# A change to a kernel

A Trainium2 kernel in Tile. Each change is traced through the code before it is run; then its result is given, and at the end why.

## The inputs

From the reference program:

~~~python
kernel_name = 'mk_adaln_d2_jaxref_r8_9d8ab7'
~~~

The reference program's inputs, by name, type and shape:

~~~text
L0_attn_x: float32 [8, 512, 128]
L0_attn_ln1_w: float32 [128]
L0_attn_ln1_b: float32 [128]
L0_attn_ln2_w: float32 [128]
L0_attn_ln2_b: float32 [128]
L0_attn_q_w: float32 [128, 128]
L0_attn_q_b: float32 [128]
L0_attn_k_w: float32 [128, 128]
L0_attn_k_b: float32 [128]
L0_attn_v_w: float32 [128, 128]
L0_attn_v_b: float32 [128]
L0_attn_o_w: float32 [128, 128]
L0_attn_o_b: float32 [128]
L0_attn_in_proj_w: float32 [128, 512]
L0_attn_conv_w: float32 [256, 4]
L0_attn_conv_b: float32 [256]
L0_attn_x_proj_w: float32 [256, 40]
L0_attn_dt_w: float32 [8, 256]
L0_attn_dt_b: float32 [256]
L0_attn_A_log: float32 [256, 16]
L0_attn_D_param: float32 [256]
L0_attn_ssm_out_w: float32 [256, 128]
L0_attn_mix_weight: float32 [128]
L0_attn_ffn_w1: float32 [128, 512]
L0_attn_ffn_b1: float32 [512]
L0_attn_ffn_w2: float32 [512, 128]
L0_attn_ffn_b2: float32 [128]
L0_ffn_Wr1: float32 [128, 32]
L0_ffn_br1: float32 [32]
L0_ffn_Wr2: float32 [32, 8]
L0_ffn_br2: float32 [8]
L0_ffn_Ws1: float32 [128, 512]
L0_ffn_bs1: float32 [512]
L0_ffn_Ws2: float32 [512, 128]
L0_ffn_bs2: float32 [128]
L0_ffn_We1: float32 [8, 128, 512]
L0_ffn_be1: float32 [8, 512]
L0_ffn_We2: float32 [8, 512, 128]
L0_ffn_be2: float32 [8, 128]
L0_c: float32 [8, 128]
L0_wmod: float32 [128, 768]
L1_attn_Wq: float32 [128, 128]
L1_attn_bq: float32 [128]
L1_attn_Wk: float32 [128, 128]
L1_attn_bk: float32 [128]
L1_attn_Wv: float32 [128, 128]
L1_attn_bv: float32 [128]
L1_ffn_W_r: float32 [128, 128]
L1_ffn_W_k: float32 [128, 128]
L1_ffn_W_v: float32 [128, 128]
L1_ffn_mu_r: float32 [128]
L1_ffn_mu_k: float32 [128]
L1_c: float32 [8, 128]
L1_wmod: float32 [128, 768]
~~~

## The kernel

This version passes the check below.

~~~python
from contextlib import ExitStack
from itertools import chain
import concourse.bass as bass
import concourse.tile as tile
from concourse import mybir
from concourse._compat import with_exitstack
F32 = mybir.dt.float32
BF16 = mybir.dt.bfloat16
U32 = mybir.dt.uint32
AF = mybir.ActivationFunctionType
ALU = mybir.AluOpType
AX = mybir.AxisListType
PSUM = bass.MemoryType.PSUM
DRAM = bass.MemoryType.DRAM
P = 128
NB = 8
T = 512
NTT = T // P
C = 128
NH, HD = 16, 8
NG = NH // 4
HV = HD + 1
DI, DS, DC, DR = 256, 16, 4, 8
NDI = DI // P
NE = 8
FF = 512
NFF = FF // P
H1, D1 = 8, 16
PADS = 65 - NB
NEG = -1.0e30
EPS = 1e-5
MIX, REST = range(2)
_VEC = [
    ("ln1_w", 1), ("ln1_b", 1), ("ln2_w", 1), ("ln2_b", 1), ("q_b", NG), ("k_b", NG),
    ("o_b", 1), ("conv_w", NDI * DC), ("conv_b", NDI), ("dt_b", NDI), ("A_log", NDI * DS),
    ("D", NDI), ("mix", 1), ("ffn_b1", NFF), ("ffn_b2", 1), ("br1", 1),
    ("b1", (NE + 1) * NFF), ("b2", NE + 1), ("mu_r", 1), ("mu_k", 1),
]
_WA = [
    ("q", NG * P), ("k", NG * P), ("v", NH * HV), ("o", NG * C), ("in", 2 * DI),
    ("xp", NDI * 80), ("so", NDI * C), ("f1", FF), ("f2", NFF * C), ("r1", 32),
]
_WB = [("qkv", 3 * C), ("r", C), ("k", C), ("v", C)]
_ROW = [("v_b", NH * HV), ("br2", NE), ("qkv_b", 3 * C)]
_CONST = [
    ("ident", P), ("mean", P), ("den", 4), ("iota", NE),
]
_MASK = [("mask", P), ("maskT", P)]
def _cols(spec):
    at, out = 0, {}
    for name, n in spec:
        out[name] = (at, at + n)
        at += n
    return out, at
VEC, NVEC = _cols(_VEC)
WA, NWA = _cols(_WA)
WB, NWB = _cols(_WB)
ROW, NROW = _cols(_ROW)
CST, NCST = _cols(_CONST)
MSK, NMSK = _cols(_MASK)
@with_exitstack
def kernel_body(
    ctx: ExitStack,
    tc: tile.TileContext,
    x: bass.AP,
    cT: bass.AP,
    wmod: bass.AP,
    wa: bass.AP,
    wb: bass.AP,
    w1: bass.AP,
    w2: bass.AP,
    dtw: bass.AP,
    wr2: bass.AP,
    vec: bass.AP,
    row: bass.AP,
    cst: bass.AP,
    msk: bass.AP,
    out: bass.AP,
):
    nc = tc.nc
    const = ctx.enter_context(tc.tile_pool(name="const", bufs=1))
    pmm = ctx.enter_context(tc.tile_pool(name="pmm", bufs=3, space=PSUM))
    dram = ctx.enter_context(tc.tile_pool(name="dram", bufs=2, space=DRAM))
    io = ctx.enter_context(tc.tile_pool(name="io", bufs=1))
    lnp = ctx.enter_context(tc.tile_pool(name="lnp", bufs=1))
    cst_sb = const.tile([P, NCST], F32, name="cst_sb")
    nc.sync.dma_start(out=cst_sb, in_=cst)
    vec_sb = const.tile([P, NVEC], F32, name="vec_sb")
    nc.scalar.dma_start(out=vec_sb, in_=vec)
    wa_sb = const.tile([P, NWA], F32, name="wa_sb")
    nc.scalar.dma_start(out=wa_sb, in_=wa)
    dtw_sb = const.tile([DR, DI], F32, name="dtw_sb")
    nc.gpsimd.dma_start(out=dtw_sb, in_=dtw)
    wr2_sb = const.tile([32, NE], F32, name="wr2_sb")
    nc.gpsimd.dma_start(out=wr2_sb, in_=wr2)
    row_sb = const.tile([P, NROW], F32, name="row_sb")
    nc.gpsimd.dma_start(out=row_sb, in_=row.partition_broadcast(P))
    def cv(name, j=0, n=1):
        a, _ = VEC[name]
        return vec_sb[:, a + j : a + j + n]
    def cw(name):
        a, b = WA[name]
        return wa_sb[:, a:b]
    def cc(name):
        a, b = CST[name]
        return cst_sb[:, a:b]
    def crow(name):
        a, b = ROW[name]
        return row_sb[:, a:b]
    ident = cc("ident")
    mean_w = cc("mean")
    den_w = cc("den")
    iota8 = cc("iota")
    ident_b = const.tile([P, P], BF16, name="ident_b")
    nc.vector.tensor_copy(ident_b, ident)
    masks_b = const.tile([P, NMSK], BF16, name="masks_b")
    mask_b, maskT_b = (masks_b[:, a:b] for a, b in (MSK["mask"], MSK["maskT"]))
    own = const.tile([P, NG + NDI * DS + 10], F32, name="own")
    qb_s = own[:, 10 : 10 + NG]
    A_sb = own[:, 10 + NG :].rearrange("p (c n) -> p c n", c=NDI)
    alpha, beta, ob_a = (own[:, k : k + 1] for k in range(1, 4))
    omu = own[:, 4:6]
    mhalf = own[:, 6:10]
    nc.gpsimd.memset(mhalf, -0.5)
    xT = const.tile([P, NB, T], F32, name="xT")
    def mm_tile(name):
        return pmm.tile([P, 512], F32, tag="mm", name=name)
    mods = []
    with tc.tile_pool(name="modp", bufs=1) as modp:
        msk_sb = modp.tile([P, NMSK], F32, name="msk_sb")
        nc.gpsimd.dma_start(out=msk_sb, in_=msk)
        nc.vector.tensor_copy(masks_b, msk_sb)
        for l in range(2):
            wm = modp.tile([P, 6, C], F32, name=f"wm{l}")
            nc.sync.dma_start(out=wm, in_=wmod[l].rearrange("p (j c) -> p j c", j=6))
            ct = modp.tile([P, NB], F32, name=f"ct{l}")
            nc.sync.dma_start(out=ct, in_=cT[l])
            st = modp.tile([P, NB], F32, name=f"st{l}")
            nc.scalar.activation(st, ct, AF.Silu)
            ps = mm_tile(f"modps{l}")
            for j in range(6):
                nc.tensor.matmul(
                    ps[:, j * NB : (j + 1) * NB], lhsT=wm[:, j, :], rhs=st, start=True, stop=True
                )
            md = const.tile([P, 6, NB], F32, name=f"mod{l}")
            nc.vector.tensor_copy(md.rearrange("p j b -> p (j b)"), ps[:, : 6 * NB])
            for j in (1, 4):
                nc.vector.tensor_scalar(md[:, j, :], md[:, j, :], 1.0, None, ALU.add)
            for j in (2, 5):
                sg = modp.tile([P, NB], F32, name=f"sg{l}_{j}")
                nc.vector.tensor_scalar(sg, md[:, j, :], 0.0, 2.0, ALU.is_ge, ALU.mult)
                ab = modp.tile([P, NB], F32, name=f"ab{l}_{j}")
                nc.scalar.activation(ab, md[:, j, :], AF.Abs)
                nc.vector.tensor_scalar(ab, ab, 0.25, None, ALU.max)
                nc.vector.scalar_tensor_tensor(
                    md[:, j, :], sg, -1.0, ab, op0=ALU.add, op1=ALU.mult
                )
            mods.append(md)
    def mod(l, j, b):
        return mods[l][:, j, b : b + 1]
    qscale = float(HD) ** -0.5
    nc.vector.tensor_scalar(qb_s, cv("q_b", 0, NG), qscale, None, ALU.mult)
    nc.scalar.activation(
        A_sb.rearrange("p c n -> p (c n)"), cv("A_log", 0, NDI * DS), AF.Exp
    )
    nc.vector.tensor_scalar(A_sb, A_sb, -1.0, None, ALU.mult)
    nc.scalar.activation(alpha, cv("mix"), AF.Sigmoid)
    nc.vector.tensor_scalar(beta, alpha, -1.0, 1.0, ALU.mult, ALU.add)
    nc.vector.tensor_mul(ob_a, alpha, cv("o_b"))
    nc.vector.tensor_scalar(omu[:, 0:1], cv("mu_r"), -1.0, 1.0, ALU.mult, ALU.add)
    nc.vector.tensor_scalar(omu[:, 1:2], cv("mu_k"), -1.0, 1.0, ALU.mult, ALU.add)
    def weave(*parts):
        live = []
        for k, (pieces, whole, begin, end) in enumerate(parts):
            live.append([begin, k, iter(pieces), (end - begin) / whole])
        while live:
            part = min(live)
            cost = next(part[2], None)
            if cost is None:
                live.remove(part)
            else:
                part[0] += cost * part[3]
    marks = []
    def mark(ins):
        marks[:] = [ins.ins]
    def paced(pieces):
        pieces, cost = iter(pieces), 0.0
        while cost is not None:
            if marks:
                with tc.issue_after(marks[0]):
                    cost = next(pieces, None)
            else:
                cost = next(pieces, None)
            if cost is not None:
                yield cost
    def alone(*parts):
        for _ in chain(*parts):
            pass
    def layernorm(dst, src, scale, bias, name, lane, cost=0.9):
        mps = mm_tile(f"{name}_m")
        nc.tensor.matmul(mps, lhsT=mean_w, rhs=src, start=True, stop=True)
        d = lnp.tile([P, T], F32, tag=f"ln_d{lane}", name=f"{name}_d")
        nc.vector.tensor_sub(d, src, mps)
        yield cost
        sq = lnp.tile([P, T], F32, tag=f"ln_s{lane}", name=f"{name}_s")
        nc.scalar.activation(sq, d, AF.Square)
        yield cost
        vps = mm_tile(f"{name}_v")
        for j in range(NTT):
            nc.tensor.matmul(
                vps[:, j : j + 1],
                lhsT=sq[:, j * P : (j + 1) * P],
                rhs=mean_w[:, 0:1],
                start=True,
                stop=True,
            )
        sd = lnp.tile([P, NTT], F32, tag=f"ln_r{lane}", name=f"{name}_r")
        nc.vector.tensor_scalar(sd, vps[:, :NTT], EPS, None, ALU.add)
        nc.gpsimd.tensor_tensor(sd, sd, mhalf, ALU.pow)
        yield cost
        rps = mm_tile(f"{name}_rb")
        for j in range(NTT):
            nc.tensor.matmul(
                rps[:, j * P : (j + 1) * P],
                lhsT=sd[:, j : j + 1].to_broadcast([P, P]),
                rhs=ident,
                start=True,
                stop=True,
            )
        nc.vector.tensor_mul(d, d, rps)
        yield cost
        if len(dst.shape) == 3:
            d = d.rearrange("p (a b) -> p a b", a=dst.shape[1])
        nc.scalar.activation(dst, d, AF.Identity, bias=bias, scale=scale)
        yield cost
    U = T // NB
    wb_sb = const.tile([P, NWB], F32, name="wb_sb")
    at2 = []
    def cwb(name):
        lo, hi = WB[name]
        return wb_sb[:, lo:hi]
    def attention2(sp, at, nb=1):
        hT = at.tile([P, NB, 2, U], F32, tag="pr", name=f"hT{sp}", bufs=2)
        for k in range(2):
            b = 2 * sp + k
            yield from layernorm(
                hT[:, :, k, :], xT[:, b, :], mod(1, 1, b), mod(1, 0, b), f"lnc{b}", MIX
            )
        qkv = at.tile([P, NB, 3, C], F32, tag="qkv", name=f"qkv{sp}", bufs=1)
        for i in range(NB):
            ps = mm_tile(f"qkv{sp}_{i}")
            nc.tensor.matmul(
                ps[:, : 3 * C],
                lhsT=hT[:, i, :, :].rearrange("p s u -> p (s u)"),
                rhs=cwb("qkv"),
                start=True,
                stop=True,
            )
            nc.vector.tensor_add(
                qkv[:, i, :, :].rearrange("p k c -> p (k c)"), ps[:, : 3 * C], crow("qkv_b")
            )
            yield 0.7
        yield from paced(attended(sp, at, nb, qkv))
    def attended(sp, at, nb, qkv):
        sc = at.tile([P, NB, NB, H1], F32, tag="sc", name=f"sc{sp}", bufs=1)
        def summed(last):
            i, pr = last
            nc.vector.tensor_reduce(
                sc[:, i, :, :].rearrange("p j h -> p (j h)"),
                pr.rearrange("p j (h d) -> p (j h) d", d=D1),
                AX.X,
                ALU.add,
            )
        last = None
        for i in range(NB):
            pr = at.tile([P, NB, C], F32, tag="pr", name=f"pr{sp}_{i}", bufs=2)
            nc.gpsimd.tensor_mul(
                pr, qkv[:, :, 1, :], qkv[:, i, 0, :].unsqueeze(1).to_broadcast([P, NB, C])
            )
            if last:
                summed(last)
            last = i, pr
            yield 0.5
        summed(last)
        scale = float(D1) ** -0.5
        s3 = [P, NB, NB, H1]
        mx = at.tile([P, NB, H1], F32, tag="mx", name=f"mx{sp}", bufs=1)
        nc.vector.tensor_reduce(mx, sc.rearrange("p i j h -> p i h j"), AX.X, ALU.max)
        nc.vector.tensor_scalar(mx, mx, 0.0, None, ALU.max)
        nc.vector.tensor_sub(sc, sc, mx.unsqueeze(2).to_broadcast(s3))
        yield 0.5
        yield 0.5
        nc.scalar.activation(sc, sc, AF.Exp, scale=scale)
        nc.scalar.activation(mx, mx, AF.Exp, scale=-scale)
        sm = at.tile([P, NB, H1], F32, tag="sm", name=f"sm{sp}", bufs=1)
        nc.vector.tensor_reduce(sm, sc.rearrange("p i j h -> p i h j"), AX.X, ALU.add)
        nc.vector.scalar_tensor_tensor(
            sm, mx, float(PADS), sm, op0=ALU.mult, op1=ALU.add
        )
        nc.vector.reciprocal(sm, sm)
        nc.vector.tensor_mul(sc, sc, sm.unsqueeze(2).to_broadcast(s3))
        kept = dram.tile([P, NB, C], F32, tag=f"ao{sp}", name=f"kept{sp}", bufs=1)
        def gathered(last):
            i, pr = last
            ao = at.tile([P, C], F32, tag="ao", name=f"ao1_{sp}_{i}", bufs=2)
            nc.vector.tensor_reduce(ao, pr.rearrange("p j c -> p c j"), AX.X, ALU.add)
            nc.sync.dma_start(out=kept[:, i, :], in_=ao)
        last = None
        for i in range(NB):
            pr = at.tile([P, NB, C], F32, tag="pr", name=f"pv{sp}_{i}", bufs=2)
            s4 = [P, NB, H1, D1]
            nc.gpsimd.tensor_mul(
                pr.rearrange("p j (h d) -> p j h d", d=D1),
                qkv[:, :, 2, :].rearrange("p j (h d) -> p j h d", d=D1),
                sc[:, i, :, :].unsqueeze(3).to_broadcast(s4),
            )
            if last:
                gathered(last)
            last = i, pr
            yield 0.5
        gathered(last)
        at2.append(kept)
    def load_x(b):
        xin = io.tile([P, NTT, C], F32, tag="xio", name=f"xin{b}")
        nc.sync.dma_start(out=xin, in_=x[b].rearrange("(j p) c -> p j c", p=P))
        ps = mm_tile(f"xT{b}")
        for j in range(NTT):
            nc.tensor.transpose(ps[:, j * P : (j + 1) * P], xin[:, j, :], ident)
        nc.scalar.copy(xT[:, b, :], ps)
    with ExitStack() as l0:
        psc = l0.enter_context(tc.tile_pool(name="psc", bufs=2, space=PSUM))
        pacc = l0.enter_context(tc.tile_pool(name="pacc", bufs=1, space=PSUM))
        act = l0.enter_context(tc.tile_pool(name="act", bufs=1))
        ssm = l0.enter_context(tc.tile_pool(name="ssm", bufs=2))
        wk = l0.enter_context(tc.tile_pool(name="wk", bufs=2))
        a2 = l0.enter_context(tc.tile_pool(name="a2", bufs=2))
        mpad = const.tile([P, NTT, 4, 32], F32, name="mpad")
        nc.gpsimd.memset(mpad, 0.0)
        def quadrant(i):
            return slice(32 * i, 32 * i + 32)
        def attention(b):
            h, xn = ready[b]
            va = act.tile([P, NTT, NH * HV + 32 - HV], F32, tag="va", name=f"va{b}", bufs=2)
            nc.gpsimd.memset(va[:, :, NH * HV :], 0.0)
            for j0 in range(0, NTT, 2):
                ps = mm_tile(f"v{b}_{j0}")
                for j in range(2):
                    nc.tensor.matmul(
                        ps[:, j * NH * HV : (j + 1) * NH * HV],
                        lhsT=xn[:, (j0 + j) * P : (j0 + j + 1) * P],
                        rhs=cw("v"),
                        start=True,
                        stop=True,
                    )
                nc.vector.tensor_add(
                    va[:, j0 : j0 + 2, : NH * HV],
                    ps[:, : 2 * NH * HV].rearrange("p (j c) -> p j c", j=2),
                    crow("v_b").unsqueeze(1).to_broadcast([P, 2, NH * HV]),
                )
                yield 0.6
            qTs, kTs, sums, avs = {}, {}, {}, {}
            def projections(g):
                ps = mm_tile(f"q{b}_{g}")
                nc.tensor.matmul(
                    ps, lhsT=cw("q")[:, g * P : (g + 1) * P], rhs=xn, start=True, stop=True
                )
                qT = act.tile([P, T], F32, tag="qT", name=f"qT{b}_{g}", bufs=2)
                nc.scalar.activation(qT, ps, AF.Identity, bias=qb_s[:, g : g + 1], scale=qscale)
                yield 0.9
                ps = mm_tile(f"k{b}_{g}")
                nc.tensor.matmul(
                    ps, lhsT=cw("k")[:, g * P : (g + 1) * P], rhs=xn, start=True, stop=True
                )
                kT = act.tile([P, T], F32, tag="kT", name=f"kT{b}_{g}", bufs=2)
                mark(nc.vector.tensor_scalar(kT, ps, cv("k_b", g), None, ALU.add))
                qTs[g], kTs[g] = qT, kT
                yield 0.9
            def products(name, n, d, mask, lhs, rhs):
                tiles = [
                    psc.tile([P, 2, 512], F32, tag="sc", name=f"{name}_{pr}") for pr in range(2)
                ]
                for i in range(4):
                    nc.tensor.matmul(
                        tiles[i // 2][:, i % 2, :n],
                        lhsT=lhs[quadrant(i)],
                        rhs=rhs[quadrant(i)],
                        start=True,
                        stop=False,
                    )
                for i in range(4):
                    nc.tensor.matmul(
                        tiles[i // 2][:, i % 2, d : d + P],
                        lhsT=ident_b,
                        rhs=mask,
                        start=False,
                        stop=True,
                    )
                return tiles
            def maxima(g, qi):
                qT, kT = qTs[g], kTs[g]
                n = (qi + 1) * P
                tiles = products(
                    f"s{b}_{g}_{qi}", n, qi * P, mask_b, qT[:, qi * P : n], kT[:, :n]
                )
                for pr in range(2):
                    mark(
                        nc.vector.tensor_reduce(
                            mpad[:, qi, 2 * pr : 2 * pr + 2, HD : HD + 1],
                            tiles[pr][:, :, :n],
                            AX.X,
                            ALU.max,
                            negate=True,
                        )
                    )
                yield 0.6 + 0.25 * (qi + 1)
            def shifts(g):
                ps = mm_tile(f"mT{b}_{g}")
                for qi in range(NTT):
                    nc.tensor.transpose(
                        ps[:, qi * P : (qi + 1) * P],
                        mpad[:, qi, :, :].rearrange("p i d -> p (i d)"),
                        ident,
                    )
                mark(nc.vector.tensor_add(qTs[g], qTs[g], ps))
                avs[g] = pacc.tile([P, T], F32, tag="acc", name=f"av{b}_{g}")
                yield 1.2
            exs = {}
            def exponentials(g, kj):
                qT, kT = qTs[g], kTs[g]
                n = T - kj * P
                tiles = products(
                    f"e{b}_{g}_{kj}", n, 0, maskT_b, kT[:, kj * P : (kj + 1) * P], qT[:, kj * P :]
                )
                ex = []
                for pr in range(2):
                    t = wk.tile([P, 2, T], F32, tag="ex", name=f"ex{b}_{g}_{kj}_{pr}")
                    nc.scalar.activation(t[:, :, :n], tiles[pr][:, :, :n], AF.Exp)
                    ex.append(t)
                exs[g, kj] = ex
                yield 0.6 + 0.25 * (NTT - kj)
            def values(g, kj):
                ex = exs.pop((g, kj))
                n = T - kj * P
                for i in range(4):
                    c0 = (4 * g + i) * HV
                    nc.tensor.matmul(
                        avs[g][quadrant(i), kj * P :],
                        lhsT=va[:, kj, c0 : c0 + 32],
                        rhs=ex[i // 2][:, i % 2, :n],
                        start=(kj == 0),
                        stop=(kj == NTT - 1),
                    )
                if kj == NTT - 1:
                    a = act.tile([P, T], F32, tag="at", name=f"at{b}_{g}", bufs=2)
                    nc.scalar.copy(a, avs.pop(g))
                    sums[g] = a
            def projected(g):
                a = sums.pop(g)
                dps = mm_tile(f"den{b}_{g}")
                for j in range(NTT):
                    nc.tensor.matmul(
                        dps[:, 4 * j : 4 * j + 4],
                        lhsT=a[:, j * P : (j + 1) * P],
                        rhs=den_w,
                        start=True,
                        stop=True,
                    )
                rd = wk.tile([P, NTT * 4], F32, tag="rd", name=f"rd{b}_{g}")
                nc.vector.reciprocal(rd, dps[:, : NTT * 4])
                yield 0.9
                rps = mm_tile(f"rb{b}_{g}")
                for j in range(NTT):
                    for i in range(4):
                        nc.tensor.matmul(
                            rps[quadrant(i), j * P : (j + 1) * P],
                            lhsT=rd[:, 4 * j + i : 4 * j + i + 1].to_broadcast([P, 32]),
                            rhs=ident,
                            start=True,
                            stop=True,
                        )
                mark(nc.vector.tensor_mul(a, a, rps))
                yield 0.9
                ps = mm_tile(f"ao{b}_{g}")
                nc.tensor.matmul(
                    ps, lhsT=cw("o")[:, g * C : (g + 1) * C], rhs=a, start=True, stop=True
                )
                if g == 0:
                    ao = wk.tile([P, T], F32, tag="th", name=f"ao_sb{b}")
                    nc.scalar.activation(ao, ps, AF.Identity, bias=ob_a, scale=alpha)
                    nc.gpsimd.tensor_add(h, h, ao)
                else:
                    nc.vector.scalar_tensor_tensor(h, ps, alpha, h, op0=ALU.mult, op1=ALU.add)
                yield 0.9
            yield from projections(0)
            for qi in range(NTT):
                yield from maxima(0, qi)
            for g in range(NG):
                yield from shifts(g)
                others = chain(
                    projections(g + 1) if g + 1 < NG else (), projected(g - 1) if g else ()
                )
                for k in range(NTT):
                    yield from exponentials(g, k)
                    next(others, None)
                    if g + 1 < NG and k:
                        alone(maxima(g + 1, k - 1))
                    values(g, k)
                    yield 0.6 + 0.25 * k
                    next(others, None)
                alone(others)
                if g + 1 < NG:
                    yield from maxima(g + 1, NTT - 1)
            yield from projected(NG - 1)
        def ssm_inputs(b, xn):
            xc, zs = [], []
            for c in range(NDI):
                ps = mm_tile(f"xs{b}_{c}")
                nc.tensor.matmul(
                    ps, lhsT=cw("in")[:, c * P : (c + 1) * P], rhs=xn, start=True, stop=True
                )
                t = act.tile([P, T], F32, tag=f"xc{c}", name=f"xc{b}_{c}")
                nc.vector.tensor_scalar(
                    t, ps, cv("conv_w", c * DC + DC - 1), cv("conv_b", c), ALU.mult, ALU.add
                )
                for j in range(1, DC):
                    nc.vector.scalar_tensor_tensor(
                        t[:, j:],
                        ps[:, : T - j],
                        cv("conv_w", c * DC + DC - 1 - j),
                        t[:, j:],
                        op0=ALU.mult,
                        op1=ALU.add,
                    )
                xc.append(t)
                yield 0.9
            for c in range(NDI):
                ps = mm_tile(f"z{b}_{c}")
                nc.tensor.matmul(
                    ps,
                    lhsT=cw("in")[:, DI + c * P : DI + (c + 1) * P],
                    rhs=xn,
                    start=True,
                    stop=True,
                )
                t = act.tile([P, T], F32, tag=f"zs{c}", name=f"zs{b}_{c}")
                nc.scalar.activation(t, ps, AF.Silu)
                zs.append(t)
            for c in range(NDI):
                nc.scalar.activation(xc[c], xc[c], AF.Silu)
            yield 1.8
            ps = mm_tile(f"xd{b}")
            for c in range(NDI):
                nc.tensor.matmul(
                    ps[:80, :],
                    lhsT=cw("xp")[:, c * 80 : (c + 1) * 80],
                    rhs=xc[c],
                    start=(c == 0),
                    stop=(c == NDI - 1),
                )
            xd = wk.tile([80, T], F32, tag="xd", name=f"xd_sb{b}", bufs=1)
            nc.scalar.copy(xd, ps[:80, :])
            yield 1.7
            bc = dram.tile([2, DS, T], F32, tag="bc", name=f"bc{b}")
            nc.sync.dma_start(out=bc[0], in_=xd[32 : 32 + DS, :])
            nc.sync.dma_start(out=bc[1], in_=xd[64 : 64 + DS, :])
            dt, dtx = [], []
            for c in range(NDI):
                ps = mm_tile(f"dt{b}_{c}")
                nc.tensor.matmul(
                    ps,
                    lhsT=dtw_sb[:, c * P : (c + 1) * P],
                    rhs=xd[0:DR, :],
                    start=True,
                    stop=True,
                )
                e = wk.tile([P, T], F32, tag="th", name=f"dte{b}_{c}")
                nc.scalar.activation(e, ps, AF.Abs, bias=cv("dt_b", c))
                nc.scalar.activation(e, e, AF.Exp, scale=-1.0)
                u = act.tile([P, T], F32, tag=f"dt{c}", name=f"dtu{b}_{c}")
                nc.vector.tensor_scalar(u, ps, cv("dt_b", c), 0.0, ALU.add, ALU.max)
                w = act.tile([P, T], F32, tag=f"dtx{c}", name=f"dtw{b}_{c}")
                nc.gpsimd.tensor_scalar(w, e, 1.0, 1.0, ALU.add, ALU.mult)
                yield 0.9
                nc.vector.scalar_tensor_tensor(e, w, -1.0, e, op0=ALU.add, op1=ALU.subtract)
                nc.gpsimd.tensor_sub(u, u, e)
                dt.append(u)
                dtx.append(w)
                yield 0.9
            yield 0.9
            for c in range(NDI):
                nc.scalar.activation(dtx[c], dtx[c], AF.Ln)
                nc.gpsimd.tensor_add(dt[c], dt[c], dtx[c])
                nc.gpsimd.tensor_mul(dtx[c], dt[c], xc[c])
            inputs[b] = xc, zs, bc, dt, dtx
        def ssm_scan(b, h, xc, zs, bc, dt, dtx):
            NN = 2
            units = [(n0, c) for n0 in range(0, DS, NN) for c in range(NDI)]
            das, bcs, summed = {}, {}, []
            def decays(n0, c):
                da = ssm.tile([P, NN, T], F32, tag="da", name=f"da{b}_{n0}_{c}", bufs=4)
                for n in range(NN):
                    nc.scalar.activation(
                        da[:, n, :], dt[c], AF.Exp, scale=A_sb[:, c, n0 + n : n0 + n + 1]
                    )
                das[n0, c] = da
            def add(n0, c, hs):
                y = xc[c]
                if n0 == 0:
                    nc.vector.scalar_tensor_tensor(
                        y, y, cv("D", c), hs[:, 0, :], op0=ALU.mult, op1=ALU.add
                    )
                    nc.gpsimd.tensor_add(y, y, hs[:, 1, :])
                else:
                    nc.vector.tensor_add(hs[:, 0, :], hs[:, 0, :], hs[:, 1, :])
                    nc.gpsimd.tensor_add(y, y, hs[:, 0, :])
            decays(*units[0])
            for u, (n0, c) in enumerate(units):
                if c == 0:
                    bcs = [
                        ssm.tile([P, NN, T], F32, tag=f"bc{k}", name=f"bc{b}_{n0}_{k}")
                        for k in range(2)
                    ]
                    for k in range(2):
                        nc.sync.dma_start(
                            out=bcs[k], in_=bc[k, n0 : n0 + NN, :].partition_broadcast(P)
                        )
                if u + 1 < len(units):
                    decays(*units[u + 1])
                da = das.pop((n0, c))
                hs = ssm.tile([P, NN, T], F32, tag="hs", name=f"hs{b}_{n0}_{c}", bufs=3)
                nc.vector.tensor_mul(
                    hs, bcs[0], dtx[c].unsqueeze(1).to_broadcast([P, NN, T])
                )
                yield 0.3
                for n in range(NN):
                    nc.vector.tensor_tensor_scan(
                        hs[:, n, :], da[:, n, :], hs[:, n, :], 0.0, ALU.mult, ALU.add
                    )
                    if n == NN - 1:
                        nc.gpsimd.tensor_mul(hs, hs, bcs[1])
                    yield 0.3
                    if n == 0 and summed:
                        add(*summed.pop())
                        yield 0.15
                summed.append((n0, c, hs))
            add(*summed.pop())
            yield 0.15
            for c in range(NDI):
                nc.gpsimd.tensor_mul(xc[c], xc[c], zs[c])
                yield 0.5
            yield 0.5
            ps = mm_tile(f"so{b}")
            for c in range(NDI):
                nc.tensor.matmul(
                    ps,
                    lhsT=cw("so")[:, c * C : (c + 1) * C],
                    rhs=xc[c],
                    start=(c == 0),
                    stop=(c == NDI - 1),
                )
            nc.vector.scalar_tensor_tensor(h, ps, beta, h, op0=ALU.mult, op1=ALU.add)
            yield 1.0
        def head(b):
            load_x(b)
            yield 0.5
            h = act.tile([P, T], F32, tag="h", name=f"h{b}", bufs=3)
            yield from layernorm(h, xT[:, b, :], mod(0, 1, b), mod(0, 0, b), f"lna{b}", MIX)
            xn = act.tile([P, T], F32, tag="xn", name=f"xn{b}", bufs=2)
            yield from layernorm(xn, h, cv("ln1_w"), cv("ln1_b"), f"ln1{b}", MIX)
            ready[b] = (h, xn)
        def tail(b, h):
            h2 = wk.tile([P, T], F32, tag="tr", name=f"h2{b}", bufs=1)
            yield from layernorm(h2, h, cv("ln2_w"), cv("ln2_b"), f"ln2{b}", REST, 1.4)
            hid = []
            for m in range(NFF):
                ps = mm_tile(f"f1{b}_{m}")
                nc.tensor.matmul(
                    ps, lhsT=cw("f1")[:, m * P : (m + 1) * P], rhs=h2, start=True, stop=True
                )
                t = wk.tile([P, T], F32, tag="hid", name=f"hid{b}_{m}", bufs=4)
                nc.scalar.activation(t, ps, AF.Gelu, bias=cv("ffn_b1", m))
                hid.append(t)
            yield 3.4
            ps = mm_tile(f"f2{b}")
            for m in range(NFF):
                nc.tensor.matmul(
                    ps,
                    lhsT=cw("f2")[:, m * C : (m + 1) * C],
                    rhs=hid[m],
                    start=(m == 0),
                    stop=(m == NFF - 1),
                )
            nc.vector.scalar_tensor_tensor(h, ps, cv("ffn_b2"), h, op0=ALU.add, op1=ALU.add)
            nc.vector.scalar_tensor_tensor(
                xT[:, b, :], h, mod(0, 2, b), xT[:, b, :], op0=ALU.mult, op1=ALU.add
            )
            yield 3.4
            hm = act.tile([P, T], F32, tag="hm", name=f"hm{b}")
            yield from layernorm(hm, xT[:, b, :], mod(0, 4, b), mod(0, 3, b), f"lnb{b}", REST, 1.4)
            yield from routing(b, hm)
        def routing(b, hm):
            ps = mm_tile(f"r1{b}")
            nc.tensor.matmul(ps[:32, :], lhsT=cw("r1"), rhs=hm, start=True, stop=True)
            r1 = wk.tile([32, T], F32, tag="tr", name=f"r1_sb{b}", bufs=1)
            nc.scalar.activation(r1, ps[:32, :], AF.Relu, bias=cv("br1")[:32])
            yield 0.9
            ps = mm_tile(f"lg{b}")
            for j in range(NTT):
                nc.tensor.matmul(
                    ps[:, j * NE : (j + 1) * NE],
                    lhsT=r1[:, j * P : (j + 1) * P],
                    rhs=wr2_sb,
                    start=True,
                    stop=True,
                )
            sh = [P, NTT, NE]
            def wide(t):
                return t.unsqueeze(2).to_broadcast(sh)
            def over(t):
                return t.unsqueeze(1).to_broadcast(sh)
            lg = wk.tile(sh, F32, tag="lg", name=f"lg_sb{b}", bufs=1)
            nc.vector.tensor_add(
                lg, ps[:, : NTT * NE].rearrange("p (j e) -> p j e", j=NTT), over(crow("br2"))
            )
            st = wk.tile([P, 6, NTT], F32, tag="rst", name=f"rst{b}")
            mx, sm, e2, t1, t2 = (st[:, k, :] for k in range(5))
            nc.vector.tensor_reduce(mx, lg, AX.X, ALU.max)
            nc.vector.tensor_sub(lg, lg, wide(mx))
            yield 0.9
            yield 0.9
            nc.scalar.activation(lg, lg, AF.Exp)
            nc.vector.tensor_reduce(sm, lg, AX.X, ALU.add)
            nc.vector.reciprocal(sm, sm)
            nc.vector.tensor_mul(lg, lg, wide(sm))
            top = wk.tile(sh, F32, tag="top", name=f"top{b}", bufs=1)
            ti = wk.tile(sh, U32, tag="ti", name=f"ti{b}", bufs=1)
            for j in range(NTT):
                nc.vector.max(top[:, j, :], lg[:, j, :])
                nc.vector.max_index(ti[:, j, :], top[:, j, :], lg[:, j, :])
            tf = wk.tile(sh, F32, tag="tf", name=f"tf{b}", bufs=1)
            nc.vector.tensor_copy(tf, ti)
            nc.vector.tensor_sub(e2, top[:, :, 1], top[:, :, 0])
            for _ in range(4):
                yield 0.9
            nc.scalar.activation(e2, e2, AF.Exp, scale=0.5)
            nc.vector.tensor_scalar(t1, e2, 1.0, None, ALU.add)
            nc.vector.reciprocal(t1, t1)
            nc.vector.tensor_mul(t2, e2, t1)
            we = wk.tile(sh, F32, tag="we", name=f"we{b}")
            nc.vector.tensor_tensor(we, over(iota8), wide(tf[:, :, 0]), ALU.is_equal)
            nc.vector.tensor_mul(we, we, wide(t1))
            nc.vector.tensor_tensor(lg, over(iota8), wide(tf[:, :, 1]), ALU.is_equal)
            nc.vector.tensor_mul(lg, lg, wide(t2))
            nc.vector.tensor_add(we, we, lg)
            routed[b] = (hm, we)
        def dispatch(b, we):
            ps = mm_tile(f"wT{b}")
            for j in range(NTT):
                nc.tensor.transpose(ps[:NE, j * P : (j + 1) * P], we[:, j, :], ident)
            wT = wk.tile([NE, T], F32, tag="tr", name=f"wT_sb{b}", bufs=1)
            nc.scalar.copy(wT, ps[:NE, :])
            wd = dram.tile([NE, T], F32, tag="wd", name=f"wd{b}")
            nc.sync.dma_start(out=wd, in_=wT)
            return wd
        def experts(b, hm, we):
            acc = wk.tile([P, T], F32, tag="moe", name=f"moe{b}", bufs=1)
            wd = None
            for e in range(NE + 1):
                we1 = wk.tile([P, FF], F32, tag="we1", name=f"we1{b}_{e}")
                nc.sync.dma_start(out=we1, in_=w1[:, e, :])
                we2 = wk.tile([P, NFF, C], F32, tag="we2", name=f"we2{b}_{e}")
                nc.sync.dma_start(out=we2, in_=w2[:, e, :, :])
                hid = []
                for m in range(NFF):
                    ps = mm_tile(f"e1{b}_{e}_{m}")
                    nc.tensor.matmul(
                        ps, lhsT=we1[:, m * P : (m + 1) * P], rhs=hm, start=True, stop=True
                    )
                    t = wk.tile([P, T], F32, tag="hid", name=f"eh{b}_{e}_{m}", bufs=4)
                    nc.scalar.activation(t, ps, AF.Silu, bias=cv("b1", e * NFF + m))
                    hid.append(t)
                yield 3.4
                if e == 1:
                    wd = dispatch(b, we)
                    yield 0.5
                if e:
                    wb = wk.tile([P, T], F32, tag="wb", name=f"wb{b}_{e}")
                    nc.sync.dma_start(out=wb, in_=wd[e - 1 : e, :].partition_broadcast(P))
                ps = mm_tile(f"e2{b}_{e}")
                for m in range(NFF):
                    nc.tensor.matmul(
                        ps,
                        lhsT=we2[:, m, :],
                        rhs=hid[m],
                        start=(m == 0),
                        stop=(m == NFF - 1),
                    )
                if e:
                    nc.vector.scalar_tensor_tensor(
                        wb, ps, cv("b2", e), wb, op0=ALU.add, op1=ALU.mult
                    )
                    nc.gpsimd.tensor_add(acc, acc, wb)
                else:
                    nc.vector.tensor_scalar(acc, ps, cv("b2", 0), None, ALU.add)
                yield 3.4
            nc.vector.scalar_tensor_tensor(
                xT[:, b, :], acc, mod(0, 5, b), xT[:, b, :], op0=ALU.mult, op1=ALU.add
            )
        ready, inputs, routed = {}, {}, {}
        nc.sync.dma_start(out=wb_sb, in_=wb)
        def finish(b, h):
            yield from tail(b, h)
            yield from experts(b, *routed.pop(b))
        def some(pieces, n):
            for _ in range(n):
                cost = next(pieces, None)
                if cost is None:
                    break
                yield cost
        def after(b):
            yield from ssm_inputs(b, ready[b][1])
        BEGUN = 8
        ahead = attention(0)
        alone(head(0), after(0), some(ahead, BEGUN))
        with tc.manual_schedule(engines={mybir.EngineType.PE, mybir.EngineType.Activation, mybir.EngineType.DVE}):
            behind, second = None, None
            for b in range(NB):
                h = ready[b][0]
                parts = [(ahead, 47.5, 0.0, 1.0)]
                parts.append((paced(ssm_scan(b, h, *inputs.pop(b))), 19.3, 0.0, 0.83))
                if b >= 3 and b % 2:
                    second = attention2((b - 3) // 2, a2)
                begun = head(b + 1) if b + 1 < NB else ()
                more = some(second, 19) if second else ()
                parts.append((chain(begun, more), 23.4 if second else 16.0, 0.1, 0.95))
                if b + 1 < NB:
                    parts.append((after(b + 1), 8.0, 0.8, 0.97))
                    ahead = attention(b + 1)
                    parts.append((some(ahead, BEGUN), 7.9, 0.85, 1.0))
                if behind:
                    parts.append((behind, 88.3, 0.0, 1.0))
                weave(*parts)
                behind = finish(b, h)
            weave((behind, 88.3, 0.0, 1.0), (second or (), 12.0, 0.0, 1.0))
    with ExitStack() as l1:
        pl1 = l1.enter_context(tc.tile_pool(name="pl1", bufs=5, space=PSUM))
        wk = l1.enter_context(tc.tile_pool(name="wk1", bufs=2))
        for sp in range(NB // 2 - 1, NB // 2):
            alone(attention2(sp, wk, 2))
        for sp in range(NB // 2):
            ao = wk.tile([P, NB, C], F32, tag="ao2", name=f"ao2_{sp}", bufs=4)
            nc.sync.dma_start(out=ao, in_=at2[sp])
            for i0 in range(0, NB, 4):
                ps = pl1.tile([P, 512], F32, tag="mm", name=f"aoT{sp}_{i0}")
                for k in range(4):
                    nc.tensor.transpose(ps[:, k * P : (k + 1) * P], ao[:, i0 + k, :], ident)
                for k in range(4):
                    i = i0 + k
                    xv = xT[:, i, :].rearrange("p (u s) -> p s u", s=NB)[:, 2 * sp : 2 * sp + 2, :]
                    nc.vector.scalar_tensor_tensor(
                        xv,
                        ps[:, k * P : (k + 1) * P].rearrange("p (s u) -> p s u", s=2),
                        mod(1, 2, i),
                        xv,
                        op0=ALU.mult,
                        op1=ALU.add,
                    )
        def mixing(b):
            hp = wk.tile([P, T + 1], F32, tag="hp", name=f"hp{b}")
            nc.gpsimd.memset(hp[:, 0:1], 0.0)
            yield from layernorm(
                hp[:, 1:], xT[:, b, :], mod(1, 4, b), mod(1, 3, b), f"lnd{b}", b % 2
            )
            mixed = []
            for k, mu in enumerate(("mu_r", "mu_k")):
                t = wk.tile([P, T], F32, tag=f"mix{k}", name=f"mix{b}_{k}")
                nc.gpsimd.tensor_scalar(
                    t, hp[:, 0:T], omu[:, k : k + 1], 0.0, ALU.mult, ALU.add
                )
                nc.vector.scalar_tensor_tensor(
                    t, hp[:, 1:], cv(mu), t, op0=ALU.mult, op1=ALU.add
                )
                mixed.append(t)
            yield 1.0
            ps = pl1.tile([P, 512], F32, tag="mm", name=f"cr{b}")
            nc.tensor.matmul(ps, lhsT=cwb("r"), rhs=mixed[0], start=True, stop=True)
            r = wk.tile([P, T], F32, tag="rg", name=f"rg{b}")
            nc.scalar.activation(r, ps, AF.Sigmoid)
            ps = pl1.tile([P, 512], F32, tag="mm", name=f"ck{b}")
            nc.tensor.matmul(ps, lhsT=cwb("k"), rhs=mixed[1], start=True, stop=True)
            kk = wk.tile([P, T], F32, tag="kk", name=f"kk{b}")
            nc.vector.tensor_scalar(kk, ps, 0.0, None, ALU.max)
            nc.scalar.activation(kk, kk, AF.Square)
            yield 1.0
            ps = pl1.tile([P, 512], F32, tag="mm", name=f"cv{b}")
            nc.tensor.matmul(ps, lhsT=cwb("v"), rhs=kk, start=True, stop=True)
            nc.vector.scalar_tensor_tensor(
                r, ps, mod(1, 5, b), r, op0=ALU.mult, op1=ALU.mult
            )
            nc.gpsimd.tensor_add(r, r, xT[:, b, :])
            yield 1.0
            ps = pl1.tile([P, 512], F32, tag="mm", name=f"oT{b}")
            for j in range(NTT):
                nc.tensor.transpose(ps[:, j * P : (j + 1) * P], r[:, j * P : (j + 1) * P], ident)
            o = wk.tile([P, NTT, C], F32, tag="xout", name=f"xout{b}")
            nc.scalar.copy(o.rearrange("p j c -> p (j c)"), ps)
            nc.sync.dma_start(out=out[b].rearrange("(j p) c -> p j c", p=P), in_=o)
            yield 1.0
        for b in range(0, NB, 2):
            weave((mixing(b), 7.0, 0.0, 1.0), (mixing(b + 1), 7.0, 0.0, 1.0))
def _pad_heads(w, n=32):
    import numpy as np
    out = np.zeros(w.shape[:-1] + (NH, n), w.dtype)
    out[..., :HD] = w.reshape(w.shape[:-1] + (NH, HD))
    return out.reshape(w.shape[:-1] + (NH * n,))
def _columns(v):
    return v.reshape(-1, P).T
def _rows(w):
    return w.reshape(-1, P, w.shape[-1]).transpose(1, 0, 2).reshape(P, -1)
def _constants():
    import numpy as np
    c = np.zeros((P, NCST), np.float32)
    def put(name, a):
        lo, hi = CST[name]
        c[: a.shape[0], lo:hi] = a
    at = np.arange(P)
    put("ident", np.eye(P))
    put("mean", np.full((P, P), 1.0 / P))
    put("den", at[:, None] == 32 * np.arange(4)[None, :] + HD)
    put("iota", np.tile(np.arange(NE), (P, 1)))
    return c
def _masks():
    import numpy as np
    at = np.arange(P)
    m = np.where(at[None, :] > at[:, None], NEG, 0.0).astype(np.float32)
    return np.concatenate([m, m.T], axis=1)
def _laid_out(g):
    import numpy as np
    def cat(spec, parts):
        out = np.concatenate([parts[name] for name, _ in spec], axis=1)
        assert out.shape[1] == sum(n for _, n in spec)
        return np.ascontiguousarray(out)
    k_b = _pad_heads(g["L0_attn_k_b"]).reshape(NH, 32)
    k_b[:, HD] = 1.0
    v_b = _pad_heads(g["L0_attn_v_b"], HV).reshape(NH, HV)
    v_b[:, HD] = 1.0
    br1 = np.zeros((P, 1), np.float32)
    br1[:32, 0] = g["L0_ffn_br1"]
    xp = g["L0_attn_x_proj_w"]
    xpw = np.zeros((DI, 80), np.float32)
    xpw[:, 0:DR] = xp[:, :DR]
    xpw[:, 32 : 32 + DS] = xp[:, DR : DR + DS]
    xpw[:, 64 : 64 + DS] = xp[:, DR + DS :]
    b1 = np.concatenate([g["L0_ffn_bs1"][None], g["L0_ffn_be1"]])
    b2 = np.concatenate([g["L0_ffn_bs2"][None], g["L0_ffn_be2"]])
    w1 = np.concatenate([g["L0_ffn_Ws1"][None], g["L0_ffn_We1"]])
    w2 = np.concatenate([g["L0_ffn_Ws2"][None], g["L0_ffn_We2"]])
    col = _columns
    vec = cat(_VEC, {
        "ln1_w": col(g["L0_attn_ln1_w"]), "ln1_b": col(g["L0_attn_ln1_b"]),
        "ln2_w": col(g["L0_attn_ln2_w"]), "ln2_b": col(g["L0_attn_ln2_b"]),
        "q_b": col(_pad_heads(g["L0_attn_q_b"])), "k_b": col(k_b.reshape(-1)),
        "o_b": col(g["L0_attn_o_b"]), "conv_w": _rows(g["L0_attn_conv_w"]),
        "conv_b": col(g["L0_attn_conv_b"]), "dt_b": col(g["L0_attn_dt_b"]),
        "A_log": _rows(g["L0_attn_A_log"]), "D": col(g["L0_attn_D_param"]),
        "mix": col(g["L0_attn_mix_weight"]), "ffn_b1": col(g["L0_attn_ffn_b1"]),
        "ffn_b2": col(g["L0_attn_ffn_b2"]), "br1": br1, "b1": col(b1.reshape(-1)),
        "b2": col(b2.reshape(-1)), "mu_r": col(g["L1_ffn_mu_r"]), "mu_k": col(g["L1_ffn_mu_k"]),
    })
    o_w = _pad_heads(np.ascontiguousarray(g["L0_attn_o_w"].T)).T
    wa = cat(_WA, {
        "q": _pad_heads(g["L0_attn_q_w"]), "k": _pad_heads(g["L0_attn_k_w"]),
        "v": _pad_heads(g["L0_attn_v_w"], HV), "o": _rows(o_w), "in": g["L0_attn_in_proj_w"],
        "xp": _rows(xpw), "so": _rows(g["L0_attn_ssm_out_w"]), "f1": g["L0_attn_ffn_w1"],
        "f2": _rows(g["L0_attn_ffn_w2"]), "r1": g["L0_ffn_Wr1"],
    })
    wb = cat(_WB, {
        "qkv": np.concatenate([g["L1_attn_Wq"].T, g["L1_attn_Wk"].T, g["L1_attn_Wv"].T], axis=1),
        "r": g["L1_ffn_W_r"].T, "k": g["L1_ffn_W_k"].T, "v": g["L1_ffn_W_v"].T,
    })
    row = cat(_ROW, {
        "v_b": v_b.reshape(1, -1), "br2": g["L0_ffn_br2"][None],
        "qkv_b": np.concatenate([g["L1_attn_bq"], g["L1_attn_bk"], g["L1_attn_bv"]])[None],
    })
    return {
        "x": g["L0_attn_x"],
        "cT": np.stack([g["L0_c"].T, g["L1_c"].T]),
        "wmod": np.stack([g["L0_wmod"], g["L1_wmod"]]),
        "wa": wa,
        "wb": wb,
        "w1": w1.transpose(1, 0, 2),
        "w2": w2.reshape(NE + 1, NFF, P, C).transpose(2, 0, 1, 3),
        "dtw": g["L0_attn_dt_w"],
        "wr2": g["L0_ffn_Wr2"],
        "vec": vec,
        "row": row,
        "cst": _constants(),
        "msk": _masks(),
    }
def kernel(**inputs):
    import numpy as np
    import concourse.bacc as bacc
    from concourse.bass_utils import run_bass_kernel_spmd
    given = {k: np.asarray(v) for k, v in inputs.items()}
    laid = {k: np.ascontiguousarray(v) for k, v in _laid_out(given).items()}
    nc = bacc.Bacc("TRN2", target_bir_lowering=False, num_devices=1)
    arrays, args = {}, []
    for name, a in laid.items():
        arrays[f"in_{name}_dram"] = a
        args.append(
            nc.dram_tensor(
                f"in_{name}_dram", a.shape, mybir.dt.from_np(a.dtype), kind="ExternalInput"
            ).ap()
        )
    args.append(nc.dram_tensor("out_0_dram", (NB, T, C), F32, kind="ExternalOutput").ap())
    with tile.TileContext(nc) as tc:
        kernel_body(tc, *args)
    r = run_bass_kernel_spmd(nc, [arrays], core_ids=[0])
    return r.results[0]["out_0_dram"]
~~~

## The check

Each version is built for the chip and then run in the instruction-level simulator with its race detector on. The run must end, and the outputs must be finite and agree with the reference within bounds. A version can fail by a data race, a semaphore race, a deadlock, NaN or inf, wrong values, a read of memory that it has not written, or a refusal by the build. The simulator fills memory that was never written with NaN and refuses most reads of bytes that still belong to an earlier tile. Tile gives a tile its slot at its first write; tiles of one tag take their slots in the order in which the code first writes them, while other ready work may be reordered; a deadlock over slots is found when the kernel is built. The race detector takes semaphore waits and drains, with what follows from them, as order. Queue order serves between TensorE's matmuls and transposes, except in the row-tile case below; on another engine it does not order a compute instruction's write after an earlier compute instruction's read, whatever the distance. It also counts as data races, when nothing orders them, two engines on one PSUM bank and 32-partition quadrant, reads included; two matmuls from different row tiles of one tiling mode into one bank and quadrant; and two Pool instructions in which different Q7 cores both read or both write the same 16 partitions, the cores being counted from each operand's start partition. A wait on an engine's compute instruction covers its earlier compute instructions. Most reads of SBUF or PSUM bytes last written under another tensor's name are refused, padding included.

## Change 1, to the kernel above

~~~diff
--- before.py
+++ after.py
@@ -830,9 +830,10 @@
                 parts.append((paced(ssm_scan(b, h, *inputs.pop(b))), 19.3, 0.0, 0.83))
                 if b >= 3 and b % 2:
                     second = attention2((b - 3) // 2, a2)
-                begun = head(b + 1) if b + 1 < NB else ()
-                more = some(second, 19) if second else ()
-                parts.append((chain(begun, more), 23.4 if second else 16.0, 0.1, 0.95))
+                if b + 1 < NB:
+                    parts.append((head(b + 1), 9.5, 0.1, 0.55))
+                if second:
+                    parts.append((some(second, 19), 15.1 if b % 2 else 9.2, 0.0, 1.0))
                 if b + 1 < NB:
                     parts.append((after(b + 1), 8.0, 0.8, 0.97))
                     ahead = attention(b + 1)
~~~

### Trace

1. The diff has one hunk, in the `for b in range(NB)` loop.
   - Removed: one part, `chain(begun, more)`, in window 0.1 to 0.95. In it all of `head(b + 1)` ran before any piece of `second`.
   - Added: `head(b + 1)` as its own part (whole 9.5, window 0.1 to 0.55).
   - Added: `some(second, 19)` as its own part (whole 15.1 for odd b, 9.2 for even b, window 0.0 to 1.0).
   - No tile, shape, pool or operand is edited, only the order in which pieces are issued. Touched through that order, among others: the `lnp` tags `ln_d0`, `ln_s0`, `ln_r0`, the `mm` PSUM tag, `xio`, `h`, `xn`, `pr`, `qkv`, and `xT`.

2. First trips, b = 0, 1, 2. `second` is None, so only `head(b + 1)` is added, with a narrower window. Its pieces cost 0.5 plus ten times 0.9, which is 9.5, and that matches the new constant. It ends near 0.55, and `after(b + 1)` begins at 0.8 and reads `ready[b][1]`. The key therefore exists when `after` first runs, and these trips raise nothing.

3. Does `second` read an `xT` row that is not yet final? At b = 3, `attention2(0, a2)` reads rows 0 and 1. `behind` at that trip is `finish(2, h)`, which writes row 2, and `head(4)` writes row 4. Rows 0 and 1 were finished by the weaves of b = 1 and b = 2. The rows are disjoint and the values are ready.

4. Trip b = 3, run by hand. In `weave` a part advances by `cost * (end - begin) / whole`.
   - `second`: 0.9 / 15.1 = 0.0596 per layernorm piece. Layernorm `lnc0` issues its pieces at 0.0 (mean matmul, `nc.vector.tensor_sub(d, src, mps)`), 0.060 (square), 0.119 (variance), 0.179 (`nc.vector.tensor_mul(d, d, rps)`) and 0.238 (`nc.scalar.activation(dst, d, ...)`).
   - `head(4)`: 0.45 / 9.5 = 0.0474 per unit of cost. `load_x(4)` issues at 0.1. Layernorm `lna4` begins at 0.1 + 0.0237 = 0.124.
   - So `lna4` writes its `d` at 0.124, between the `lnc0` pieces at 0.119 and 0.179.

5. Do the two layernorms use separate buffers? `attention2` passes `MIX` as lane and `head` also passes `MIX`. Both therefore take `tag=f"ln_d{lane}"`, which is `ln_d0`, from `lnp`, opened with `bufs=1`. There is one slot. `tail` uses `REST`, so the previous version kept one user per lane: `behind` on `REST`, and the chained pair on `MIX`. That chain was what separated `head` from `second`.

6. Can the slot be handed over? `lnc0_d` takes it at 0.0. `lna4_d` gets it only once every accessor of `lnc0_d` is done. Those still to be issued at 0.124 are the vector `tensor_mul(d, d, rps)` at 0.179 and the scalar activation at 0.238.

7. Could the vector engine skip ahead to that multiply? The weave runs under `tc.manual_schedule(engines={PE, Activation, DVE})`, which names all three engines concerned, so their streams follow the written order. The Trainium skill's ScalarE and VectorE queues are also strict FIFO. On DVE the order is:
   - `lnc0` sub, at 0.0
   - `lna4` sub, at 0.124, needing the `ln_d0` slot
   - `lnc0` mul, at 0.179, whose completion is needed to free that slot

   The second waits on the third, and the third stands behind the second on the same engine. That is a cycle with no way out. The PSUM side does not loosen it, because the blocked instruction needs an SBUF slot.

8. Is the interleaving only marginal? The window from 0.0 to 0.238 contains 0.124 with wide margins, and the arithmetic is fixed when the kernel is traced. No run-time timing enters, so the cycle is present on every schedule that keeps the written DVE order. Later odd trips, b = 5, start a fresh `attention2` at 0.0 against `head(6)` at 0.1 with the same numbers. At b = 7 there is no head, so no clash arises there.

9. Other places. At even b, `second` resumes at piece 20, past its ten layernorm pieces and the eight qkv pieces, so it does not touch `MIX`. `pr`, `sc` and `qkv` remain private to `second`. `xio` remains private to `head`, which alone allocates `h` and `xn`. No new data race or unwritten read shows, since Tile still orders accesses to each tile.

10. Weighing: the single fault found is the circular wait over slot `ln_d0` at b = 3, met while the kernel is built, before any value is computed. The one point of doubt is the exact effect of `manual_schedule`, whose name and engine set point to written order. The forecast is a deadlock over slots.

Verdict before the run: it deadlocks (chance of passing: 4 in 100).

### Result

The version deadlocked.

~~~text
DeadlockException: Deadlock detected!
Tile va5_6690 (needed by I-6691, InstMemset from kernel.py::344) is waiting for a slot of tag 'va' of pool 'act' (bufs=2); all of that tag's slots are held by va3_3835, va4_5256.
Tile we12_2_4757 (needed by I-4758, InstDMACopy from kernel.py::770) is waiting for a slot of tag 'we1' of pool 'wk' (bufs=2); all of that tag's slots are held by we12_0_4480, we12_1_4610.
Tile we22_2_4759 (needed by I-4760, InstDMACopy from kernel.py::772) is waiting for a slot of tag 'we2' of pool 'wk' (bufs=2); all of that tag's slots are held by we22_0_4482, we22_1_4612.
Tile bc3_6_0_4411 (needed by I-4413, InstDMACopy from kernel.py::624) is waiting for a slot of tag 'bc0' of pool 'ssm' (bufs=2); all of that tag's slots are held by bc3_2_0_4179, bc3_4_0_4300.
Tile bc3_6_1_4412 (needed by I-4414, InstDMACopy from kernel.py::624) is waiting for a slot of tag 'bc1' of pool 'ssm' (bufs=2); all of that tag's slots are held by bc3_2_1_4180, bc3_4_1_4301.
Tile xin6_7068 (needed by I-7069, InstDMACopy from kernel.py::325) is waiting for a slot of tag 'xio' of pool 'io' (bufs=1); all of that tag's slots are held by xin5_5634.
Tile lna4_d_4249 (needed by I-4250, InstTensorTensor from kernel.py::203) is waiting for a slot of tag 'ln_d0' of pool 'lnp' (bufs=1); all of that tag's slots are held by lnc0_d_4084.
Tile e3_0_3_0_4282 (needed by I-4284, InstMatmult from kernel.py::383) is waiting for a slot of tag 'sc' of pool 'psc' (bufs=2); all of that tag's slots are held by s3_1_1_0_4256, s3_1_1_1_4257.
If the tiles on a line above must be live at the same time, raise bufs= for their tag or give some of them another tag.
  line 1017, in kernel: with tile.TileContext(nc) as tc:
~~~

## Trying a fix

Steps 5 to 7 found it: lna4_d waits for tag ln_d0 (bufs=1), held by lnc0_d; the other lines queue behind. The repair tried here supplies attention2's layernorms separate d, square and r; the idle second pr slot spares 4 KiB of new SBUF.

~~~diff
--- before.py
+++ after.py
@@ -197,11 +197,17 @@
         for _ in chain(*parts):
             pass
-    def layernorm(dst, src, scale, bias, name, lane, cost=0.9):
+    def layernorm(dst, src, scale, bias, name, lane, cost=0.9, both=None):
         mps = mm_tile(f"{name}_m")
         nc.tensor.matmul(mps, lhsT=mean_w, rhs=src, start=True, stop=True)
-        d = lnp.tile([P, T], F32, tag=f"ln_d{lane}", name=f"{name}_d")
+        if both is None:
+            d = lnp.tile([P, T], F32, tag=f"ln_d{lane}", name=f"{name}_d")
+        else:
+            d = both[:, 0, :]
         nc.vector.tensor_sub(d, src, mps)
         yield cost
-        sq = lnp.tile([P, T], F32, tag=f"ln_s{lane}", name=f"{name}_s")
+        if both is None:
+            sq = lnp.tile([P, T], F32, tag=f"ln_s{lane}", name=f"{name}_s")
+        else:
+            sq = both[:, 1, :]
         nc.scalar.activation(sq, d, AF.Square)
         yield cost
@@ -244,6 +250,7 @@
         for k in range(2):
             b = 2 * sp + k
+            both = at.tile([P, 2, T], F32, tag="pr", name=f"lnw{b}", bufs=2)
             yield from layernorm(
-                hT[:, :, k, :], xT[:, b, :], mod(1, 1, b), mod(1, 0, b), f"lnc{b}", MIX
+                hT[:, :, k, :], xT[:, b, :], mod(1, 1, b), mod(1, 0, b), f"lnc{b}", 2, both=both
             )
         qkv = at.tile([P, NB, 3, C], F32, tag="qkv", name=f"qkv{sp}", bufs=1)
~~~

ln_d0, ln_s0 and ln_r0 now serve only head in that weave. The scratch takes one pr slot and hT the other; the second layernorm reuses the first's slot after its last activation, and pr0_0 follows. Each is 4096 bytes, so only ln_r2 adds space, 32 bytes. The remaining risk is a hidden cycle on another tag or engine from the new interleaving; each mm tile is consumed within its own piece, so passing is likely. Chance of passing: 87 in 100.

The patched version passed the check.

The run confirms that `attention2` with its own scratch interleaves with `head` without a slot cycle; the patched version was not run on a chip. The patch cures the fault and keeps the separate windows. It gives up the idle second `pr` slot: the next `attention2`'s first `d` waits for an earlier `pv` tile's release. No hunk was tested alone, and no other place to mend shows.

## Why change 1 failed

The deciding rule comes from the check's slot rule and the code: where one tag has one slot and the engine order is fixed, a second tile's first write may not stand, on one engine, ahead of a use of the earlier tile or of anything that such a use waits for.

Before the change `chain(begun, more)` protected these lines, because it finished the head before any piece of `second`.

On a chip. The build stops while the instructions are being ordered, so no program exists and nothing reaches a chip.

The trace in hindsight. Steps 4 to 7 decided it and hold: the weave positions recount correctly, and step 5 found the one-slot lane shared by two users.

Step 7 rested on a reading of `manual_schedule` by its name and engine set, which step 10 marked as the doubt; the deadlock agrees with that reading. The clash that step 8 expected at b = 5 was never reached in the failing version. The patched version passed, so no fault that the patch leaves in place was hidden behind the first. The patch also takes away any later clash on lane 0, that of b = 5 included, so the pass does not tell whether that one was there.

To carry over. When two generators that ran in a chain become separate woven parts, list the tags they share, with the number of slots of each, and compare the issue times of one part's last uses with the other's first write. Under a fixed engine order, a first write that finds every slot of its tag held is a slot deadlock if the uses that would free a slot, or anything they wait for, stand behind it on its engine.
